# A change to a kernel

A Trainium2 kernel in raw Bass. Each change is traced through the code before it is run; then its result is given, and at the end why.

## The inputs

From the reference program:

~~~python
kernel_name = 'mk_gnn_resnorm_d2_gnn_r8_44e15b'
~~~

The reference program's inputs, by name, type and shape:

~~~text
x: float32 [6250, 128]
src: int32 [100000]
dst: int32 [100000]
edge_type_8: int32 [100000]
L0_gnn_bases: float32 [3, 4, 128, 128]
L0_gnn_comp: float32 [3, 8, 4]
L0_gnn_root: float32 [3, 128, 128]
L0_gnn_bias: float32 [3, 128]
L0_gnn_bn_weight: float32 [2, 128]
L0_gnn_bn_bias: float32 [2, 128]
L1_gnn_W_in: float32 [128, 64]
L1_gnn_b_in: float32 [64]
L1_gnn_W_out: float32 [64, 128]
L1_gnn_b_out: float32 [128]
~~~

## The kernel

This version passes the check below. Parts that the changes do not touch are left out, as marked.

~~~python
from contextlib import ExitStack
import numpy as np
import concourse.bass as bass
from concourse import mybir
ALU = mybir.AluOpType
ACT = mybir.ActivationFunctionType
F32 = mybir.dt.float32
F16 = mybir.dt.float16
BF16 = mybir.dt.bfloat16
I32 = mybir.dt.int32
N, E, D, H = 6250, 100000, 128, 64
R, BASES, LAYERS, HOPS = 8, 4, 3, 3
EPS = 1e-5
BW = 512
NB = -(-N // BW)
NP = NB * BW
NBLK = -(-N // 128)
NROW = NBLK * 128
LAST = N - (NBLK - 1) * 128
EP, EC = 125, 800
assert EP * EC == E
B = 16
Q = B // 2
NG = E // 256 + NB
NT = 2 * NG
NIT = -(-NT // B)
LAST_B = NT - B * (NIT - 1)
CH = 4
NCH = B // CH
LAST_CH = -(-LAST_B // CH)
NCHUNK = NCH * (NIT - 1) + LAST_CH
NTP = CH * NCHUNK
WB = 4
HI = BW // 128
TH = R * HI
DC = 6
DCOLS = DC * NIT * LAYERS
SB = 8
PB = 4
GROUP = 2 * 128
NODST = 1048576.0
NPAIR = R // 2
CROW = 2 * NBLK
CU = 16
CU2 = CU // 2
BY_ACT = 5
SU = 16
SH = SU // 2
EMPTY = 2048
RUNB = -(-NT // 128)
NSI = EC // SU
CUTS = (36, 43, NSI)
PAIR = 2048
# ... lines 54 to 56 left out
def fills(words):
    parts, at = [], 0
    while at < words:
        p = 128 if words - at >= 256 else (words - at) // 2
        per = min(EMPTY, (words - at) // p // 2 * 2)
        parts.append((at, p, per))
        at += p * per
    return parts
def build(nc, x, src, dst, etype, bases, comp, root, bias, bn_w, bn_b, w_in, b_in, w_out, b_out, out):
    with ExitStack() as ctx:
        def sb(name, shape, dt=F32):
            return ctx.enter_context(nc.sbuf_tensor(name, shape, dt))
        def sem(name):
            return ctx.enter_context(nc.semaphore(name))
        def dram(name, shape, dt=F32):
            return nc.dram_tensor(name, shape, dt).ap()
# ... lines 73 to 77 left out
        inv_sqrt_dram = dram("inv_sqrt", (NROW,))
        xT = sb("xT", [128, NP])
        agg = sb("agg", [128, NP])
        cur = sb("cur", [128, NP])
        bufD = sb("bufD", [128, NP])
        bufE = sb("bufE", [128, NP])
# ... lines 84 to 88 left out
        address = {k: sb(f"address_{k}", [EP, EC]) for k in ("dst", "src")}
        bucket = {k: sb(f"bucket_{k}", [128, NTP // 2], I32) for k in ("dst", "src")}
        bucket_pairs = sb("bucket_pairs", [128, NCHUNK], I32)
        moves = sb("moves", [1, 2, NB], I32)
        unsorted = sb("unsorted", [1, 1], I32)
        next_dst = sb("next_dst", [EP, 2], I32)
        weights = sb("weights", [128, R, D])
        bases_sb = sb("bases_sb", [128, BASES, D])
        comp_sb = sb("comp_sb", [128, LAYERS * R * BASES])
        root_sb = sb("root_sb", [128, LAYERS, D])
        bias_sb = sb("bias_sb", [128, LAYERS])
        bn_sb = sb("bn_sb", [128, 2, LAYERS - 1])
        w_in_sb = sb("w_in_sb", [128, H])
        w_out_sb = sb("w_out_sb", [H, D])
        b_in_sb = sb("b_in_sb", [H, 1])
        b_out_sb = sb("b_out_sb", [128, 1])
        iota = sb("iota", [128, BW])
        iota_types = sb("iota_types", [128, 3 * TH])
        iota16 = sb("iota16", [128, R * NBLK], F16)
        iota_group = sb("iota_group", [128, NTP // 2])
        ident = sb("ident", [128, 128])
        ident16 = sb("ident16", [128, 128], BF16)
        ones = sb("ones", [128, 128])
        mean_w = sb("mean_w", [128, 128])
        earlier = sb("earlier", [128, 128])
        zeros16 = sb("zeros16", [128, BW], F16)
        eps = sb("eps", [128, 1])
# ... lines 116 to 125 left out
        def part(buf, at, cols, rows=EP, dt=F32):
            v = buf[0:rows, at:at + cols]
            return v if dt is F32 else v.bitcast(dt)
# ... lines 129 to 141 left out
        AT = 4 * EC + 2 * DCOLS
        DHOT = NBLK + 1 + 128
# ... lines 144 to 153 left out
        HOT = R * NBLK + 128
# ... lines 155 to 158 left out
        AT = NB * 64
# ... lines 160 to 176 left out
        psum = ctx.enter_context(nc.psum_tensor("psum", [128, 8, 512], F32))
        edges_in, params_in, rows_in, bases_in = sem("edges_in"), sem("params_in"), sem("rows_in"), sem("bases_in")
        constants = sem("constants")
        dve_step = sem("dve_step")
# ... lines 181 to 194 left out
        deg_done, deg_out_s, inv_clear, inv_in = sem("deg_done"), sem("deg_out_s"), sem("inv_clear"), sem("inv_in")
        scale_clear, scale_in = sem("scale_clear"), sem("scale_in")
        written = {k: [sem(f"written_{k}{h}") for h in range(2)] for k in ("dst", "src")}
        slots_ready = sem("slots_ready")
        weights_ready = sem("weights_ready")
        table_mm, table_act, table_dve = sem("table_mm"), sem("table_act"), sem("table_dve")
        table_out = [sem(f"table_out{s}") for s in range(4)]
        tables_used = sem("tables_used")
        root_mm, root_kept = sem("root_mm"), sem("root_kept")
        staged = sem("staged")
        gathered = [sem(f"gathered{b}") for b in range(B)]
        sel_ready, summed, added = sem("sel_ready"), sem("summed"), sem("added")
        hot_types, types_turned, types_kept, weight_rows, norms = sem("hot_types"), sem("types_turned"), sem("types_kept"), sem("weight_rows"), sem("norms")
        var_ready, std_ready, affine_ready, act_layer = sem("var_ready"), sem("std_ready"), sem("affine_ready"), sem("act_layer")
        ln_in, ln_mean, ln_centred, ln_square = sem("ln_in"), sem("ln_mean"), sem("ln_centred"), sem("ln_square")
        ln_var, ln_std, ln_out = sem("ln_var"), sem("ln_std"), sem("ln_out")
        proj_mm, proj_kept, hop_scaled = sem("proj_mm"), sem("proj_kept"), sem("hop_scaled")
        hop_turned, hop_kept = sem("hop_turned"), sem("hop_kept")
        hop_out = [sem(f"hop_out{s}") for s in range(8)]
        agg_clear = sem("agg_clear")
        out_mm, out_biased = sem("out_mm"), sem("out_biased")
        out_turned, out_kept = sem("out_turned"), sem("out_kept")
        stored = sem("stored")
        passed = sem("passed")
        chunk = [slice(c * BW, (c + 1) * BW) for c in range(NB)]
        live = [slice(c * BW, min((c + 1) * BW, N)) for c in range(NB)]
        NXT = -(-NBLK // 4)
        HB = 7
        assert NBLK % HB == 0
        NHB = NBLK // HB
        CONVS = LAYERS + HOPS
        CONSTANTS = 14
        EMPTIES = ((edge_rows[E:2 * E, :], 2 * E), (placed["src"], 256 * NT), (placed["dst"], 2 * (128 * NT + E)))
        EMPTY_OUT = 16 * sum(len(fills(words)) for _, words in EMPTIES)
        PARAMS = 5 + LAYERS + 2 * (LAYERS - 1)
        blocks_of = [range(4 * m, min(4 * m + 4, NBLK)) for m in range(NXT)]
        def tiles(k, i, b=0):
            return NT * k + B * i + b
        def groups_of(k, i, q=0):
            return NG * k + Q * i + q
        def chunks(k, i, c=0):
            return NCHUNK * k + NCH * i + c
        def gathers(k, i, b):
            return 16 * ((NIT if b < LAST_B else NIT - 1) * k + i + 1)
        def turn_loop(engine, turn):
            with engine.Fori(0, NIT - 1) as i:
                turn(i, B)
            turn(NIT - 1, LAST_B)
        def apart(engine):
            engine.sem_inc(passed, 1)
        block = ctx.enter_context(nc.Block())
        @block.sync
        def _(sp):
            sp.dma_start(bases_sb[:, :, :], bases[0].rearrange("b i o -> i b o")).then_inc(bases_in, 16)
            sp.dma_start(comp_sb[:, :], comp.rearrange("(a l) r b -> a (l r b)", a=1).to_broadcast([128, LAYERS * R * BASES])).then_inc(bases_in, 16)
            sp.dma_start(dst_i, dst.rearrange("(p c) -> p c", p=EP)).then_inc(edges_in, 16)
            sp.dma_start(type_i, etype.rearrange("(p c) -> p c", p=EP)).then_inc(edges_in, 16)
# ... lines 252 to 255 left out
            sp.dma_start(rows[0:LAST, full, :], x[full * 128:N, :]).then_inc(rows_in, 16)
            sp.wait_ge(empty_set, 2)
            for rows_of, words in EMPTIES:
                for at, p, per in fills(words):
                    sp.dma_start(rows_of.rearrange("n w -> (n w)")[at:at + p * per].rearrange("(p n) -> p n", p=p),
                                 staging[0:p, 0:per]).then_inc(empty_out, 16)
            sp.dma_start(root_sb[:, :, :], root.rearrange("l i o -> i l o")).then_inc(params_in, 16)
            for layer in range(LAYERS):
                sp.dma_start(bias_sb[:, layer:layer + 1], bias[layer].rearrange("(o a) -> o a", a=1)).then_inc(params_in, 16)
            for layer in range(LAYERS - 1):
                sp.dma_start(bn_sb[:, 0, layer:layer + 1], bn_w[layer].rearrange("(o a) -> o a", a=1)).then_inc(params_in, 16)
                sp.dma_start(bn_sb[:, 1, layer:layer + 1], bn_b[layer].rearrange("(o a) -> o a", a=1)).then_inc(params_in, 16)
            sp.dma_start(w_in_sb[:, :], w_in).then_inc(params_in, 16)
            sp.dma_start(w_out_sb[:, :], w_out).then_inc(params_in, 16)
            sp.dma_start(b_in_sb[:, :], b_in.rearrange("(p a) -> p a", a=1)).then_inc(params_in, 16)
            sp.dma_start(b_out_sb[:, :], b_out.rearrange("(p a) -> p a", a=1)).then_inc(params_in, 16)
            def table(layer):
                for nb in range(NBLK):
                    n = NBLK * layer + nb
                    sp.wait_ge(table_act, n + 1)
                    if layer:
                        sp.wait_ge(table_dve, NBLK * (layer - 1) + nb + 1)
                    sp.dma_start(msg_table[nb * 128 * R:(nb + 1) * 128 * R, :].rearrange("(p r) d -> p (r d)", r=R),
                                 table_stage[:, n % 4, :]).then_inc(table_out[n % 4], 16)
            def load_runs(k, runs):
                for j in range(RUNB):
                    p = min(128, NT - j * 128)
                    sp.dma_start(runs[0:p, j, :, :].rearrange("p e w -> p (e w)"),
                                 placed[k][j * 128 * 128:(j * 128 + p) * 128, :].rearrange("(p e) w -> p (e w)", p=p)).then_inc(runs_in, 16)
# ... lines 285 to 305 left out
            for h in range(HI):
                sp.dma_start(inv_count[h:3 * TH:HI, 0:full * 128].rearrange("p (b n) -> p b n", n=128),
                             by_type[:, 0:full * BW].rearrange("a (b n) -> a b n", n=BW)[:, :, h * 128:(h + 1) * 128]).then_inc(inv_in, 16)
            sp.dma_start(inv_count[0:3 * TH:HI, full * 128:(full + 1) * 128], by_type[:, full * BW:NROW]).then_inc(inv_in, 16)
            for layer in range(1, LAYERS):
                sp.wait_ge(weights_ready, layer)
                sp.dma_start(bases_sb[:, :, :], bases[layer].rearrange("b i o -> i b o")).then_inc(bases_in, 16)
                table(layer)
            for h in range(2):
                sp.wait_ge(written["src"][h], 16 * SH * NSI)
            load_runs("src", late_runs)
            sp.wait_ge(deg_done, 1)
            sp.dma_start(inv_sqrt_dram.rearrange("(b n) -> b n", b=NBLK), deg_out).then_inc(deg_out_s, 16)
            sp.wait_ge(scale_clear, 1)
            sp.wait_ge(deg_out_s, 16)
            sp.dma_start(bufE[0:H, 0:NROW], inv_sqrt_dram.rearrange("(a n) -> a n", a=1).to_broadcast([H, NROW])).then_inc(scale_in, 16)
            for hop in range(HOPS):
                for m in range(NHB):
                    n = NHB * hop + m
                    sp.wait_ge(hop_kept, n + 1)
                    sp.dma_start(hop_table[m * HB * 128:(m + 1) * HB * 128, :].rearrange("(b p) d -> p b d", p=128),
                                 hop_stage[:, m, 0:HB * H].rearrange("p (b d) -> p b d", d=H)).then_inc(hop_out[m], 16)
            for m in range(NXT):
                sp.wait_ge(out_kept, m + 1)
                bl = blocks_of[m]
                nfull = sum((b + 1) * 128 <= N for b in bl)
                if nfull:
                    sp.dma_start(out[bl[0] * 128:(bl[0] + nfull) * 128, :].rearrange("(b p) d -> p b d", p=128),
                                 cur[:, m * BW:m * BW + nfull * D].rearrange("p (b d) -> p b d", d=D)).then_inc(stored, 16)
                else:
                    sp.dma_start(out[bl[0] * 128:N, :], cur[0:LAST, m * BW:m * BW + D]).then_inc(stored, 16)
            sp.wait_ge(stored, 16 * NXT)
        @block.gpsimd
        def _(pool):
# ... lines 340 to 347 left out
            g.memset(mean_w[:, :], 1.0 / D).then_inc(constants, 1)
            g.iota(iota[:, :], [[1, BW]], base=0, channel_multiplier=0, allow_small_or_imprecise_dtypes=True).then_inc(constants, 1)
            g.iota(iota16[:, :], [[1, R * NBLK]], base=0, channel_multiplier=0, allow_small_or_imprecise_dtypes=True).then_inc(constants, 1)
            g.iota(iota_group[:, :], [[1, NTP // 2]], base=0, channel_multiplier=0, allow_small_or_imprecise_dtypes=True).then_inc(constants, 1)
            g.iota(iota_types[:, :], [[0, 3], [1, TH]], base=0, channel_multiplier=0, allow_small_or_imprecise_dtypes=True).then_inc(constants, 1)
            pool.wait_ge(constants, 10)
            for m in (ident, ident16):
# ... lines 355 to 359 left out
            def place(k, first, last):
                def turn(i, peeled=False):
                    for h in range(2):
                        if not peeled:
                            pool.wait_ge(written[k][h], 16 * SH * i)
                        here = slice(h * SH, (h + 1) * SH)
                        g.tensor_copy(stage_addr[:, here], address[k][:, bass.ds(SU * i + h * SH, SH)]).then_inc(placing[k], 1)
                        g.tensor_copy(stage_pay[:, here, :], payload[k][:, bass.ds(SU * i + h * SH, SH), :]).then_inc(placing[k], 1)
                        pool.wait_ge(placing[k], 4 * i + 2 * h + 2)
                        apart(pool)
                        for c in range(h * SH, (h + 1) * SH):
                            g.indirect_dma_start(out=placed[k][0:128 * NT, :], out_offset=bass.IndirectOffsetOnAxis(ap=stage_addr[:, c:c + 1], axis=0),
                                                 in_=stage_pay[:, c, :], in_offset=None).then_inc(written[k][h], 16)
# ... lines 373 to 377 left out
            def gather(k):
                table, width = (msg_table, D) if k < LAYERS else (hop_table, H)
                def turn(i, n):
                    for b in range(n):
                        if b % CH == 0:
                            pool.wait_ge(staged, chunks(k, i, b // CH) + 1)
                        pool.wait_ge(summed, tiles(k, i, b) + 1)
                        apart(pool)
                        g.indirect_dma_start(out=msg[:, b, 0:width], out_offset=None, in_=table,
                                             in_offset=bass.IndirectOffsetOnAxis(ap=stage_idx[:, b:b + 1], axis=0)).then_inc(gathered[b], 16)
                turn_loop(pool, turn)
            def squares(n):
                for c in range(NB):
                    at = NB * n + c
                    pool.wait_ge(ln_centred, at + 1)
                    if c >= 4:
                        pool.wait_ge(ln_var, at - 3)
                    g.tensor_tensor(sel[:, c % 4, :], agg[:, chunk[c]], agg[:, chunk[c]], ALU.mult).then_inc(ln_square, 1)
            pool.wait_ge(empty_out, EMPTY_OUT)
            pool.wait_ge(places_ready, 1)
# ... lines 398 to 420 left out
        def _(act):
            a = nc.scalar
            def stage(i, c):
                a.copy(stage_idx[:, c * CH:(c + 1) * CH], slots[:, bass.ds(B * i + c * CH, CH), 0]).then_inc(staged, 1)
            def conv(k):
                if k in (0, LAYERS):
                    act.wait_ge(slots_ready, 1 if k == 0 else 2)
                for c in range(NCH):
                    if k:
                        for b in range(c * CH, (c + 1) * CH):
                            act.wait_ge(gathered[b], gathers(k - 1, NIT - 1 if b < LAST_B else NIT - 2, b))
                    stage(0, c)
                def ahead(i, n):
                    for c in range(n):
                        for b in range(c * CH, (c + 1) * CH):
                            act.wait_ge(gathered[b], gathers(k, i, b))
                        stage(i + 1, c)
                with act.Fori(0, NIT - 2) as i:
                    ahead(i, NCH)
                ahead(NIT - 2, LAST_CH)
            def count_low():
                o = R * NBLK
                act.wait_ge(keys_ready, 1)
                def half(i, h, peeled=False):
                    for u in range(CU2 * h, CU2 * h + BY_ACT):
                        last = a.activation(away[:, u, :], iota16[0:EP, 0:128], ACT.Abs, bias=dst_low[:, bass.ds(CU * i + u, 1)], scale=-1.0)
                    last.then_inc(away_ready, 1)
                    act.wait_ge(away_ready, 2 * i + h + 1)
                    if not peeled:
                        act.wait_ge(counted, CU * i + CU2 * h + BY_ACT - CU)
                    a.activation(hot[:, CU2 * h:CU2 * h + BY_ACT, o:o + 128], away[:, CU2 * h:CU2 * h + BY_ACT, :],
                                 ACT.Relu, bias=ones[0:EP, 0:1], scale=-1.0).then_inc(low_ready, 1)
                for h in range(2):
                    half(0, h, peeled=True)
# ... lines 455 to 457 left out
            def keep_types():
                act.sem_inc(types_kept, WB)
                def keep(i, c):
                    act.wait_ge(types_turned, WB + WB * i + c + 1)
                    act.wait_ge(weight_rows, WB * i + c + 1)
                    a.copy(type_rows[:, c, :], psum[0:3 * TH, 4 + c, :]).then_inc(types_kept, 1)
                with act.Fori(0, NCHUNK // WB) as i:
                    for c in range(WB):
                        keep(i, c)
                for c in range(NCHUNK % WB):
                    keep(NCHUNK // WB, c)
            def table(layer):
                for nb in range(NBLK):
                    n = NBLK * layer + nb
                    act.wait_ge(table_mm, n + 1)
                    if n >= 4:
                        act.wait_ge(table_out[n % 4], 16 * (n // 4))
                    if layer == 0:
                        a.copy(table_stage[:, n % 4, 512:1024], psum[:, 2 * (n % 3) + 1, :])
                    a.copy(table_stage[:, n % 4, 0:512], psum[:, 2 * (n % 3), :]).then_inc(table_act, 1)
            def root_part(layer):
                for c in range(NB):
                    act.wait_ge(root_mm, NB * layer + c + 1)
                    a.activation(agg[:, chunk[c]], psum[:, c % 6, :], ACT.Identity, bias=bias_sb[:, layer:layer + 1]).then_inc(root_kept, 1)
            act.wait_ge(params_in, 16 * PARAMS)
            act.wait_ge(constants, CONSTANTS)
            for m in range(NXT):
                act.wait_ge(x_turned, m + 1)
                w = len(blocks_of[m]) * 128 if m < NXT - 1 else LAST
                a.copy(xT[:, m * BW:m * BW + w], psum[:, m % 4, 0:w]).then_inc(x_kept, 1)
            act.wait_ge(empty_out, EMPTY_OUT)
            table(0)
# ... lines 490 to 494 left out
            for layer in range(LAYERS):
# ... lines 496 to 500 left out
                act.wait_ge(var_ready, layer + 1)
                a.activation(affine[:, 0:1], moments[:, 1:2], ACT.Sqrt, bias=eps[:, 0:1]).then_inc(std_ready, 1)
                act.wait_ge(affine_ready, layer + 1)
                for c in range(NB):
                    a.activation(cur[:, live[c]], agg[:, live[c]], ACT.Relu, bias=affine[:, 3:4], scale=affine[:, 2:3]).then_inc(act_layer, 1)
                table(layer + 1)
                root_part(layer + 1)
            def deviations(n):
                for c in range(NB):
                    at = NB * n + c
                    act.wait_ge(ln_var, at + 1)
                    if c >= 4:
                        act.wait_ge(ln_out, at - 3)
                    a.activation(sel[:, 4 + c % 4, :], psum[:, 4 + c % 4, :], ACT.Sqrt, bias=eps[:, 0:1]).then_inc(ln_std, 1)
            deviations(0)
            for c in range(NB):
                act.wait_ge(proj_mm, c + 1)
                a.activation(cur[0:H, chunk[c]], psum[0:H, c % 4, :], ACT.Identity, bias=b_in_sb[:, 0:1]).then_inc(proj_kept, 1)
            for hop in range(HOPS):
                for m in range(NHB):
                    act.wait_ge(hop_turned, NHB * hop + m + 1)
                    if hop:
                        act.wait_ge(hop_out[m], 16 * hop)
                    a.copy(hop_stage[:, m, 0:HB * H], psum[:, m, 0:HB * H]).then_inc(hop_kept, 1)
                conv(LAYERS + hop)
            for c in range(NB):
                act.wait_ge(out_mm, c + 1)
                a.activation(cur[:, chunk[c]], psum[:, c % 8, :], ACT.Identity, bias=b_out_sb[:, 0:1], scale=1.0 / (HOPS + 1)).then_inc(out_biased, 1)
            deviations(1)
            for m in range(NXT):
                act.wait_ge(out_turned, m + 1)
                w = len(blocks_of[m]) * D
                a.copy(cur[:, m * BW:m * BW + w], psum[:, m % 4, 0:w]).then_inc(out_kept, 1)
        @block.tensor
        def _(pe):
# ... lines 536 to 550 left out
            def edges_before(n):
                pe.wait_ge(hist_ready, n + 1)
                t.matmul(psum[0:EP, 6, 0:NB], earlier[0:EP, 0:EP], hist[:, 0:NB], start=True, stop=True)
                t.matmul(psum[:, 7, 0:NB + 1], ones[0:EP, :], hist[:, :], start=True, stop=True).then_inc(base_ready, 1)
            def count_types():
                def product(low, high, **flags):
                    return t.matmul(psum[:, 4, 0:R * NBLK], low, high, skip_group_check=True, **flags)
                product(zeros16[0:EP, 0:128], zeros16[0:EP, 0:R * NBLK], start=True, stop=False)
                with pe.Fori(0, EC // CU) as i:
                    for u in range(CU):
# ... lines 561 to 563 left out
                        product(hot[:, u, R * NBLK:R * NBLK + 128], hot[:, u, 0:R * NBLK], start=False, stop=False).then_inc(counted, 1)
                product(zeros16[0:EP, 0:128], zeros16[0:EP, 0:R * NBLK], start=False, stop=True).then_inc(counted, 1)
                pe.wait_ge(inv_found, 1)
                for j in range(NPAIR):
# ... lines 568 to 571 left out
                def turn_types(i, c):
                    pe.wait_ge(hot_types, WB * i + c + 1)
                    pe.wait_ge(types_kept, WB * i + c + 1)
                    for j in range(CH):
                        last = t.matmul(psum[0:3 * TH, 4 + c, j * 128:(j + 1) * 128], type_hot[:, c * CH + j, :],
                                        ident16[:, :], start=True, stop=True)
                    last.then_inc(types_turned, 1)
                def spread_weights(i, c):
                    pair = pe.value_load(bucket_pairs[0:1, bass.ds(WB * i + c, 1)], min_val=0, max_val=PAIR * PAIR - 1)
                    columns = (pair & (PAIR - 1), pair >> (PAIR.bit_length() - 1))
                    pe.wait_ge(types_kept, WB + WB * i + c + 1)
                    pe.wait_ge(norms, WB * i + c + 1)
                    apart(pe)
                    for j in range(CH):
                        last = t.matmul(psum[:, c, j * 128:(j + 1) * 128], type_rows[:, c, j * 128:(j + 1) * 128],
                                        inv_count_from[:, bass.ds(columns[j // 2], 128)], start=True, stop=True)
                    last.then_inc(weight_rows, 1)
# ... lines 589 to 601 left out
            def turn_runs(n, runs):
                pe.wait_ge(runs_in, 16 * RUNB * (n + 1))
                for w in range(2):
                    for j in range(RUNB):
                        p = min(128, NT - j * 128)
                        last = t.transpose(psum[:, 2 * w + j // 4, j % 4 * 128:j % 4 * 128 + p], runs[0:p, j, :, w], ident[0:p, 0:p])
                last.then_inc(runs_turned, 1)
# ... lines 609 to 621 left out
            def root_product(layer, source):
                pe.wait_ge(table_act, NBLK * (layer + 1))
                if layer:
                    pe.wait_ge(table_dve, NBLK * layer)
                for c in range(NB):
                    if c >= 6:
                        pe.wait_ge(root_kept, NB * layer + c - 5)
                    t.matmul(psum[:, c % 6, :], root_sb[:, layer, :], source[:, chunk[c]], start=True, stop=True).then_inc(root_mm, 1)
            def degree(block, low, **flags):
                return t.matmul(psum[0:NBLK, 7, 0:128], block, low, skip_group_check=True, **flags)
            def conv(k):
                width = D if k < LAYERS else H
                if k < LAYERS:
                    pe.wait_ge(root_kept, NB * (k + 1))
                def turn(i, n):
                    for b in range(n):
                        pe.wait_ge(sel_ready, tiles(k, i, b) + 1)
                        pe.wait_ge(gathered[b], gathers(k, i, b))
                        if b % 2 == 0:
                            pe.wait_ge(added, groups_of(k, i, b // 2) + 1)
                        t.matmul(psum[0:width, b // 2 % PB, :], msg[:, b, 0:width], sel[:, b % SB, :],
                                 start=b % 2 == 0, stop=b % 2 == 1).then_inc(summed, 1)
                        if k < LAYERS and b < DC:
                            pe.wait_ge(degree_ready, DC * (NIT * k + i) + b + 1)
                            u = degree_hot[:, b, :]
                            degree(u[:, 0:NBLK], u[:, NBLK + 1:NBLK + 129], start=False, stop=False).then_inc(degrees, 1)
                turn_loop(pe, turn)
            def moments_of(n):
                for c in range(NB):
                    at = NB * n + c
                    pe.wait_ge(ln_in, at + 1)
                    if c >= 4:
                        pe.wait_ge(ln_centred, at - 3)
                    t.matmul(psum[:, c % 4, :], mean_w[:, :], agg[:, chunk[c]], start=True, stop=True).then_inc(ln_mean, 1)
                for c in range(NB):
                    at = NB * n + c
                    pe.wait_ge(ln_square, at + 1)
                    if c >= 4:
                        pe.wait_ge(ln_std, at - 3)
                    t.matmul(psum[:, 4 + c % 4, :], mean_w[:, :], sel[:, c % 4, :], start=True, stop=True).then_inc(ln_var, 1)
            pe.wait_ge(x_kept, NXT)
            pe.wait_ge(weights_ready, 1)
# ... lines 664 to 675 left out
            for layer in range(LAYERS):
                conv(layer)
                if layer < LAYERS - 1:
                    pe.wait_ge(weights_ready, layer + 2)
                    table_blocks(layer + 1, cur, 0, NBLK)
                    root_product(layer + 1, cur)
            degree(zeros16[0:EP, 0:NBLK], zeros16[0:EP, 0:128], start=False, stop=True).then_inc(degrees, 1)
            pe.wait_ge(added, PB + groups_of(LAYERS, 0))
            turn_runs(1, late_runs)
            pe.wait_ge(slots_ready, 2)
            moments_of(0)
            for c in range(NB):
                pe.wait_ge(ln_out, c + 1)
                if c >= 4:
                    pe.wait_ge(proj_kept, c - 3)
                t.matmul(psum[0:H, c % 4, :], w_in_sb[:, :], xT[:, chunk[c]], start=True, stop=True).then_inc(proj_mm, 1)
            for hop in range(HOPS):
                for m in range(NHB):
                    pe.wait_ge(hop_scaled, NB * hop + min((m + 1) * HB * 128 - 1, NP - 1) // BW + 1)
                    if m == 0:
                        pe.wait_ge(proj_kept, NB)
                    for j in range(HB):
                        nb = m * HB + j
                        last = t.transpose(psum[:, m, j * H:(j + 1) * H], cur[0:H, nb * 128:(nb + 1) * 128], ident[0:H, 0:H])
                    last.then_inc(hop_turned, 1)
                pe.wait_ge(hop_kept, NHB * (hop + 1))
                conv(LAYERS + hop)
            for c in range(NB):
                pe.wait_ge(hop_scaled, NB * HOPS + c + 1)
                if c >= 8:
                    pe.wait_ge(out_biased, c - 7)
                t.matmul(psum[:, c % 8, :], w_out_sb[:, :], bufD[0:H, chunk[c]], start=True, stop=True).then_inc(out_mm, 1)
            pe.wait_ge(out_biased, NB)
            moments_of(1)
            for m in range(NXT):
                pe.wait_ge(ln_out, NB + m + 1)
                if m >= 4:
                    pe.wait_ge(out_kept, m - 3)
                for j, nb in enumerate(blocks_of[m]):
                    last = t.transpose(psum[:, m % 4, j * 128:(j + 1) * 128], xT[:, nb * 128:(nb + 1) * 128], ident[:, :])
                last.then_inc(out_turned, 1)
        @block.vector
        def _(dve):
            v = nc.vector
            steps = [0]
            def link(ins):
                steps[0] += 1
                ins.then_inc(dve_step, 1)
                dve.wait_ge(dve_step, steps[0])
            def make_weights(layer):
                dve.wait_ge(bases_in, 16 * (layer + 2))
# ... lines 727 to 817 left out
                def rank_link(ins):
                    ranked[0] += 1
                    ins.then_inc(rank_step, 1)
                    dve.wait_ge(rank_step, ranked[0])
# ... lines 822 to 828 left out
            def hot_turn(i, peeled=False):
                for u in range(CU):
                    if not peeled:
                        dve.wait_ge(counted, CU * i + u + 1 - CU)
                    last = v.tensor_scalar(hot[:, u, 0:o], iota16[0:EP, 0:o], type_block[:, bass.ds(CU * i + u, 1)], None, ALU.is_equal)
                    if u % CU2 >= BY_ACT:
                        last = v.tensor_scalar(hot[:, u, o:o + 128], iota16[0:EP, 0:128], dst_low[:, bass.ds(CU * i + u, 1)], None, ALU.is_equal)
                    last.then_inc(hot_ready, 1)
# ... lines 837 to 856 left out
            def keep_slots(k, n):
                dve.wait_ge(runs_turned, n + 1)
                if n == 0:
                    link(v.memset(slots[:, NT:NTP, 0], 0.0))
                    link(v.memset(slots[:, NT:NTP, 1], NODST))
                for h, (lo, hi) in enumerate(((0, BW), (BW, NT))):
                    link(v.tensor_copy(slots[:, lo:hi, 0], psum[:, h, 0:hi - lo]))
                    last = v.scalar_tensor_tensor(out=slots[:, lo:hi, 1].rearrange("p (g t) -> p g t", t=2),
                                                  in0=bucket[k][:, lo // 2:hi // 2].unsqueeze(2).to_broadcast([128, (hi - lo) // 2, 2]),
                                                  scalar=-float(HI), in1=psum[:, 2 + h, 0:hi - lo].rearrange("p (g t) -> p g t", t=2),
                                                  op0=ALU.mult, op1=ALU.add)
                    if h == 0:
                        link(last)
                last.then_inc(slots_ready, 1)
                dve.wait_ge(slots_ready, n + 1)
            def table(layer):
                for nb in range(NBLK):
                    n = NBLK * layer + nb
                    dve.wait_ge(table_mm, n + 1)
                    if n >= 4:
                        dve.wait_ge(table_out[n % 4], 16 * (n // 4))
                    v.tensor_copy(table_stage[:, n % 4, 512:1024], psum[:, 2 * (n % 3) + 1, :]).then_inc(table_dve, 1)
            def conv(k):
                width = D if k < LAYERS else H
                which = "dst" if k < LAYERS else "src"
                if k < LAYERS:
                    for s in range(4):
                        dve.wait_ge(table_out[s], 16 * len(range(s, NBLK * (k + 1), 4)))
                    dve.wait_ge(root_kept, NB * (k + 1))
                else:
                    for m in range(NHB):
                        dve.wait_ge(hop_out[m], 16 * (k - LAYERS + 1))
                def select(i, b):
                    dve.wait_ge(summed, B + tiles(k, i, b) + 1 - SB)
                    column = bass.ds(B * i + b, 1)
                    weight = (norm[:, column], ALU.is_equal, ALU.mult) if k < LAYERS else (None, ALU.is_equal)
                    v.tensor_scalar(sel[:, b % SB, :], iota[:, :], slots[:, column, 1], *weight).then_inc(sel_ready, 1)
                    if k < LAYERS and b < DC:
                        at = DC * (NIT * k + i) + b
                        dve.wait_ge(degrees, at + 1)
                        u = degree_hot[:, b, :]
                        v.tensor_scalar(u[:, 0:NBLK], iota16[0:EP, 0:NBLK], src_block[:, bass.ds(at, 1)], None, ALU.is_equal)
                        v.tensor_scalar(u[:, NBLK + 1:NBLK + 129], iota16[0:EP, 0:128], src_low[:, bass.ds(at, 1)], None,
                                        ALU.is_equal).then_inc(degree_ready, 1)
                def add(i, q, column):
                    dve.wait_ge(summed, B + tiles(k, i) + 2 * q + 2)
                    dve.wait_ge(added, PB + groups_of(k, i, q))
                    at = agg[0:width, bass.ds(column * HI, BW)]
                    v.tensor_tensor(at, at, psum[0:width, q % PB, :], ALU.add).then_inc(added, 1)
                def turn(i, n):
                    columns = []
                    for q in range(n // 2):
                        columns.append(dve.value_load(bucket[which][0:1, bass.ds(Q * i + q, 1)], min_val=0, max_val=(NB - 1) * 128))
                        select(i, 2 * q)
                        select(i, 2 * q + 1)
                        if q >= 2:
                            add(i, q - 2, columns[q - 2])
                    add(i, n // 2 - 2, columns[-2])
                    add(i, n // 2 - 1, columns[-1])
                turn_loop(dve, turn)
                dve.wait_ge(added, PB + groups_of(k + 1, 0))
            def edge_weights():
                def hot_types_of(i, c):
                    dve.wait_ge(types_turned, WB * i + c + 1)
                    v.tensor_tensor(type_hot[:, c * CH:(c + 1) * CH, :],
                                    type_f[:, bass.ds((WB * i + c) * CH, CH)].unsqueeze(2).to_broadcast([128, CH, 3 * TH]),
                                    iota_types[:, :].unsqueeze(1).to_broadcast([128, CH, 3 * TH]), ALU.is_equal).then_inc(hot_types, 1)
                def take(i, c):
                    dve.wait_ge(weight_rows, WB + WB * i + c + 1)
                    dve.wait_ge(norms, WB * i + c + 1)
                    for j in range(CH):
                        at = bass.ds((WB * i + c) * CH + j, 1)
                        last = v.scalar_tensor_tensor(out=unread[:, c * CH + j, :], in0=iota[:, 0:128], scalar=low_f[:, at],
                                                      in1=psum[:, c, j * 128:(j + 1) * 128], op0=ALU.is_equal, op1=ALU.mult,
                                                      accum_out=norm[:, at])
                    last.then_inc(norms, 1)
# ... lines 933 to 946 left out
            def normalise(n, other):
                base = NB * n
                for c in range(NB):
                    if n:
                        dve.wait_ge(out_biased, c + 1)
                    v.tensor_tensor(agg[:, chunk[c]], xT[:, chunk[c]], other[:, chunk[c]], ALU.add).then_inc(ln_in, 1)
                for c in range(NB):
                    dve.wait_ge(ln_mean, base + c + 1)
                    v.tensor_tensor(agg[:, chunk[c]], agg[:, chunk[c]], psum[:, c % 4, :], ALU.subtract).then_inc(ln_centred, 1)
                for c in range(NB):
                    dve.wait_ge(ln_std, base + c + 1)
                    link(v.reciprocal(sel[:, 4 + c % 4, :], sel[:, 4 + c % 4, :]))
                    v.tensor_tensor(xT[:, chunk[c]], agg[:, chunk[c]], sel[:, 4 + c % 4, :], ALU.mult).then_inc(ln_out, 1)
            keep_slots("dst", 0)
            link(v.tensor_copy(type_t, slots[:, :, 0]))
# ... lines 962 to 968 left out
            for layer in range(LAYERS):
# ... lines 970 to 972 left out
                if layer == 0:
                    v.memset(bufE[0:H, NROW:NP], 0.0).then_inc(scale_clear, 1)
                if layer == LAYERS - 1:
                    break
# ... lines 977 to 983 left out
                link(v.tensor_tensor(affine[:, 0:1], moments[:, 0:1], affine[:, 2:3], ALU.mult))
                v.tensor_tensor(affine[:, 3:4], bn_sb[:, 1, layer:layer + 1], affine[:, 0:1], ALU.subtract).then_inc(affine_ready, 1)
                table(layer + 1)
            dve.wait_ge(degrees, DC + DCOLS + 1)
            link(v.tensor_copy(deg_f, psum[0:NBLK, 7, 0:128]))
            v.tensor_scalar(deg_r, deg_f, 1.0, None, ALU.max).then_inc(deg_ready, 1)
            dve.wait_ge(root_ready, 1)
            link(v.reciprocal(deg_r, deg_r))
            v.scalar_tensor_tensor(out=deg_out, in0=deg_f, scalar=0.0, in1=deg_r, op0=ALU.is_gt, op1=ALU.mult).then_inc(deg_done, 1)
            keep_slots("src", 1)
            normalise(0, agg)
            dve.wait_ge(scale_in, 16)
            scale, total, hop_cur = bufE[0:H, :], bufD[0:H, :], cur[0:H, :]
            for c in range(NB):
                dve.wait_ge(proj_kept, c + 1)
                link(v.tensor_copy(total[:, chunk[c]], hop_cur[:, chunk[c]]))
                v.tensor_tensor(hop_cur[:, chunk[c]], hop_cur[:, chunk[c]], scale[:, chunk[c]], ALU.mult).then_inc(hop_scaled, 1)
            for hop in range(HOPS):
                link(v.memset(agg[0:H, :], 0.0))
                conv(LAYERS + hop)
                for c in range(NB):
                    link(v.tensor_tensor(hop_cur[:, chunk[c]], agg[0:H, chunk[c]], scale[:, chunk[c]], ALU.mult))
                    last = v.tensor_tensor(total[:, chunk[c]], total[:, chunk[c]], hop_cur[:, chunk[c]], ALU.add)
                    if hop < HOPS - 1:
                        link(last)
                        last = v.tensor_tensor(hop_cur[:, chunk[c]], hop_cur[:, chunk[c]], scale[:, chunk[c]], ALU.mult)
                    last.then_inc(hop_scaled, 1)
            normalise(1, cur)
_INS = ["x", "src", "dst", "edge_type_8", "L0_gnn_bases", "L0_gnn_comp", "L0_gnn_root", "L0_gnn_bias", "L0_gnn_bn_weight",
        "L0_gnn_bn_bias", "L1_gnn_W_in", "L1_gnn_b_in", "L1_gnn_W_out", "L1_gnn_b_out"]
def kernel(**inputs):
    import concourse.bacc as bacc
    from concourse.bass_utils import run_bass_kernel_spmd
    nc = bacc.Bacc("TRN2", target_bir_lowering=False, num_devices=1)
    arrays, args = {}, []
    for name in _INS:
        a = np.ascontiguousarray(inputs[name])
        arrays[f"in_{name}"] = a
        args.append(nc.dram_tensor(f"in_{name}", a.shape, mybir.dt.from_np(a.dtype), kind="ExternalInput").ap())
    args.append(nc.dram_tensor("out", (N, D), F32, kind="ExternalOutput").ap())
    build(nc, *args)
    return run_bass_kernel_spmd(nc, [arrays], core_ids=[0]).results[0]["out"]
~~~

## The check

Each version is built for the chip and then run in the instruction-level simulator with its race detector on. The run must end, and the outputs must be finite and agree with the reference within bounds. A version can fail by a data race, a semaphore race, a deadlock, NaN or inf, wrong values, a read of memory that it has not written, or a refusal by the build. The simulator fills memory that was never written with NaN and refuses most reads of bytes that still belong to an earlier tile.

## Change 1, to the kernel above

~~~diff
--- before.py
+++ after.py
@@ -98,9 +98,9 @@
         root_sb = sb("root_sb", [128, LAYERS, D])
         bias_sb = sb("bias_sb", [128, LAYERS])
         bn_sb = sb("bn_sb", [128, 2, LAYERS - 1])
-        w_in_sb = sb("w_in_sb", [128, H])
-        w_out_sb = sb("w_out_sb", [H, D])
-        b_in_sb = sb("b_in_sb", [H, 1])
+        w_in_sb = sb("w_in_sb", [128, 2 * H])
+        w_out_sb = sb("w_out_sb", [2 * H, D])
+        b_in_sb = sb("b_in_sb", [2 * H, 1])
         b_out_sb = sb("b_out_sb", [128, 1])
         iota = sb("iota", [128, BW])
         iota_types = sb("iota_types", [128, 3 * TH])
@@ -208,6 +208,7 @@
         var_ready, std_ready, affine_ready, act_layer = sem("var_ready"), sem("std_ready"), sem("affine_ready"), sem("act_layer")
         ln_in, ln_mean, ln_centred, ln_square = sem("ln_in"), sem("ln_mean"), sem("ln_centred"), sem("ln_square")
         ln_var, ln_std, ln_out = sem("ln_var"), sem("ln_std"), sem("ln_out")
+        squares_used, first_kept = sem("squares_used"), sem("first_kept")
         proj_mm, proj_kept, hop_scaled = sem("proj_mm"), sem("proj_kept"), sem("hop_scaled")
         hop_turned, hop_kept = sem("hop_turned"), sem("hop_kept")
         hop_out = [sem(f"hop_out{s}") for s in range(8)]
@@ -226,7 +227,7 @@
         CONSTANTS = 14
         EMPTIES = ((edge_rows[E:2 * E, :], 2 * E), (placed["src"], 256 * NT), (placed["dst"], 2 * (128 * NT + E)))
         EMPTY_OUT = 16 * sum(len(fills(words)) for _, words in EMPTIES)
-        PARAMS = 5 + LAYERS + 2 * (LAYERS - 1)
+        PARAMS = 8 + LAYERS + 2 * (LAYERS - 1)
         blocks_of = [range(4 * m, min(4 * m + 4, NBLK)) for m in range(NXT)]
         def tiles(k, i, b=0):
             return NT * k + B * i + b
@@ -265,9 +266,11 @@
             for layer in range(LAYERS - 1):
                 sp.dma_start(bn_sb[:, 0, layer:layer + 1], bn_w[layer].rearrange("(o a) -> o a", a=1)).then_inc(params_in, 16)
                 sp.dma_start(bn_sb[:, 1, layer:layer + 1], bn_b[layer].rearrange("(o a) -> o a", a=1)).then_inc(params_in, 16)
-            sp.dma_start(w_in_sb[:, :], w_in).then_inc(params_in, 16)
-            sp.dma_start(w_out_sb[:, :], w_out).then_inc(params_in, 16)
-            sp.dma_start(b_in_sb[:, :], b_in.rearrange("(p a) -> p a", a=1)).then_inc(params_in, 16)
+            for half in range(2):
+                here = slice(half * H, (half + 1) * H)
+                sp.dma_start(w_in_sb[:, here], w_in).then_inc(params_in, 16)
+                sp.dma_start(w_out_sb[here, :], w_out).then_inc(params_in, 16)
+                sp.dma_start(b_in_sb[here, :], b_in.rearrange("(p a) -> p a", a=1)).then_inc(params_in, 16)
             sp.dma_start(b_out_sb[:, :], b_out.rearrange("(p a) -> p a", a=1)).then_inc(params_in, 16)
             def table(layer):
                 for nb in range(NBLK):
@@ -318,8 +321,13 @@
             sp.dma_start(inv_sqrt_dram.rearrange("(b n) -> b n", b=NBLK), deg_out).then_inc(deg_out_s, 16)
             sp.wait_ge(scale_clear, 1)
             sp.wait_ge(deg_out_s, 16)
-            sp.dma_start(bufE[0:H, 0:NROW], inv_sqrt_dram.rearrange("(a n) -> a n", a=1).to_broadcast([H, NROW])).then_inc(scale_in, 16)
+            def load_scale():
+                sp.dma_start(bufE[0:H, 0:NROW], inv_sqrt_dram.rearrange("(a n) -> a n", a=1).to_broadcast([H, NROW])).then_inc(scale_in, 16)
+            load_scale()
             for hop in range(HOPS):
+                if hop == HOPS - 1:
+                    sp.wait_ge(squares_used, 1)
+                    load_scale()
                 for m in range(NHB):
                     n = NHB * hop + m
                     sp.wait_ge(hop_kept, n + 1)
@@ -513,9 +521,11 @@
                         act.wait_ge(ln_out, at - 3)
                     a.activation(sel[:, 4 + c % 4, :], psum[:, 4 + c % 4, :], ACT.Sqrt, bias=eps[:, 0:1]).then_inc(ln_std, 1)
             deviations(0)
+            act.wait_ge(deg_out_s, 16)
             for c in range(NB):
                 act.wait_ge(proj_mm, c + 1)
-                a.activation(cur[0:H, chunk[c]], psum[0:H, c % 4, :], ACT.Identity, bias=b_in_sb[:, 0:1]).then_inc(proj_kept, 1)
+                a.activation(cur[0:H, chunk[c]], psum[0:H, c % 4, :], ACT.Identity, bias=b_in_sb[0:H, 0:1]).then_inc(proj_kept, 1)
+                a.activation(bufD[H:2 * H, chunk[c]], psum[H:2 * H, c % 4, :], ACT.Identity, bias=b_in_sb[H:2 * H, 0:1]).then_inc(first_kept, 1)
             for hop in range(HOPS):
                 for m in range(NHB):
                     act.wait_ge(hop_turned, NHB * hop + m + 1)
@@ -687,13 +697,13 @@
             for c in range(NB):
                 pe.wait_ge(ln_out, c + 1)
                 if c >= 4:
-                    pe.wait_ge(proj_kept, c - 3)
-                t.matmul(psum[0:H, c % 4, :], w_in_sb[:, :], xT[:, chunk[c]], start=True, stop=True).then_inc(proj_mm, 1)
+                    pe.wait_ge(first_kept, c - 3)
+                t.matmul(psum[:, c % 4, :], w_in_sb[:, :], xT[:, chunk[c]], start=True, stop=True).then_inc(proj_mm, 1)
             for hop in range(HOPS):
                 for m in range(NHB):
                     pe.wait_ge(hop_scaled, NB * hop + min((m + 1) * HB * 128 - 1, NP - 1) // BW + 1)
-                    if m == 0:
-                        pe.wait_ge(proj_kept, NB)
+                    if hop == 0 and m == 0:
+                        pe.wait_ge(first_kept, NB)
                     for j in range(HB):
                         nb = m * HB + j
                         last = t.transpose(psum[:, m, j * H:(j + 1) * H], cur[0:H, nb * 128:(nb + 1) * 128], ident[0:H, 0:H])
@@ -704,7 +714,7 @@
                 pe.wait_ge(hop_scaled, NB * HOPS + c + 1)
                 if c >= 8:
                     pe.wait_ge(out_biased, c - 7)
-                t.matmul(psum[:, c % 8, :], w_out_sb[:, :], bufD[0:H, chunk[c]], start=True, stop=True).then_inc(out_mm, 1)
+                t.matmul(psum[:, c % 8, :], w_out_sb[:, :], bufD[:, chunk[c]], start=True, stop=True).then_inc(out_mm, 1)
             pe.wait_ge(out_biased, NB)
             moments_of(1)
             for m in range(NXT):
@@ -993,21 +1003,30 @@
             keep_slots("src", 1)
             normalise(0, agg)
             dve.wait_ge(scale_in, 16)
-            scale, total, hop_cur = bufE[0:H, :], bufD[0:H, :], cur[0:H, :]
+            scale, sums, scaled, edge_sums = bufE[0:H, :], bufD[0:H, :], cur[0:H, :], agg[0:H, :]
             for c in range(NB):
                 dve.wait_ge(proj_kept, c + 1)
-                link(v.tensor_copy(total[:, chunk[c]], hop_cur[:, chunk[c]]))
-                v.tensor_tensor(hop_cur[:, chunk[c]], hop_cur[:, chunk[c]], scale[:, chunk[c]], ALU.mult).then_inc(hop_scaled, 1)
+                v.tensor_tensor(scaled[:, chunk[c]], scaled[:, chunk[c]], scale[:, chunk[c]], ALU.mult).then_inc(hop_scaled, 1)
+            v.tensor_tensor(scale, scale, scale, ALU.mult).then_inc(dve_step, 1)
+            steps[0] += 1
             for hop in range(HOPS):
-                link(v.memset(agg[0:H, :], 0.0))
+                link(v.memset(edge_sums, 0.0))
                 conv(LAYERS + hop)
-                for c in range(NB):
-                    link(v.tensor_tensor(hop_cur[:, chunk[c]], agg[0:H, chunk[c]], scale[:, chunk[c]], ALU.mult))
-                    last = v.tensor_tensor(total[:, chunk[c]], total[:, chunk[c]], hop_cur[:, chunk[c]], ALU.add)
-                    if hop < HOPS - 1:
-                        link(last)
-                        last = v.tensor_tensor(hop_cur[:, chunk[c]], hop_cur[:, chunk[c]], scale[:, chunk[c]], ALU.mult)
-                    last.then_inc(hop_scaled, 1)
+                if hop == HOPS - 1:
+                    break
+                for c in range(NB):
+                    v.tensor_tensor(scaled[:, chunk[c]], edge_sums[:, chunk[c]], scale[:, chunk[c]], ALU.mult).then_inc(hop_scaled, 1)
+                if hop == 0:
+                    link(v.tensor_copy(sums, edge_sums))
+                else:
+                    link(v.tensor_tensor(sums, sums, edge_sums, ALU.add))
+                if hop == HOPS - 2:
+                    dve.wait_ge(hop_scaled, NB * HOPS)
+                    dve.sem_inc(squares_used, 1)
+            dve.wait_ge(scale_in, 32)
+            for c in range(NB):
+                link(v.tensor_tensor(sums[:, chunk[c]], sums[:, chunk[c]], edge_sums[:, chunk[c]], ALU.add))
+                v.tensor_tensor(sums[:, chunk[c]], sums[:, chunk[c]], scale[:, chunk[c]], ALU.mult).then_inc(hop_scaled, 1)
             normalise(1, cur)
 _INS = ["x", "src", "dst", "edge_type_8", "L0_gnn_bases", "L0_gnn_comp", "L0_gnn_root", "L0_gnn_bias", "L0_gnn_bn_weight",
         "L0_gnn_bn_bias", "L1_gnn_W_in", "L1_gnn_b_in", "L1_gnn_W_out", "L1_gnn_b_out"]
~~~

### Trace

1. The diff, hunk by hunk.
- Hunk 1: `w_in_sb` becomes [128,128], `w_out_sb` [128,128], `b_in_sb` [128,1].
- Hunk 2: new semaphores `squares_used`, `first_kept`.
- Hunk 3: `PARAMS` goes from 12 to 15.
- Hunk 4: three parameter DMAs become six, one per half.
- Hunk 5: `load_scale()` runs a second time before hop 2, after `squares_used >= 1`; `bufE[0:H, 0:NROW]`, `scale_in`.
- Hunk 6: ACT waits `deg_out_s >= 16` and copies `psum[64:128, c % 4]` into `bufD[64:128]`, raising `first_kept`.
- Hunk 7: the projection matmul writes 128 partitions; two PE waits move from `proj_kept` to `first_kept`.
- Hunk 8: the output matmul reads `bufD[:, chunk[c]]`, K = 128.
- Hunk 9: DVE squares `scale` in place, accumulates raw `edge_sums` in `bufD[0:64]`, scales at the end after `scale_in >= 32`.

2. Parameter count. DMAs on `params_in`: root 1, bias 3, bn 4, halves 6, `b_out` 1, total 15. `PARAMS = 8 + 3 + 4 = 15`. The six destinations are disjoint and each source shape matches ([128,64], [64,128], [64,1]). SBUF grows by 256 bytes per partition for `w_in_sb`; the total cannot be formed from the printed lines.

3. Arithmetic. With s the scale and h0 the projection, the old code gave total = h0 + s·E1 + s·E2 + s·E3, and gathered `hop_cur` = s·s·E. The new code gathers `edge_sums * scale` with scale = s², and forms (E1+E2+E3)·s in `bufD[0:64]`. The K = 128 matmul with `w_out` stacked twice gives W^T(sums) + W^T(h0). Padded columns 6272..6655 of `bufE` stay 0 after squaring. Only rounding differs.

4. Operand legality. The new activation has input, bias and output all starting at partition 64. PSUM outputs are [128,512] fp32, one bank. The new DVE ops have both SBUF inputs at partition 0 and a free size of NP = 6656. ACT waiting on `deg_out_s`, which one SP DMA raises by 16, depends only on `deg_done`, raised before `normalise(0, agg)`, so it adds no cycle.

5. Projection banks. For c = 4 PE waits `first_kept >= 1` before overwriting bank 0; for c = 12, `first_kept >= 9` (c = 8, bank 0). Does this also cover the first activation's read of `psum[0:64]`? Both run on ACT, whose queue the Trainium skill (PSUM — Partial Sum Buffer) calls strict FIFO, and the `first_kept` activation is issued second. The hop 0 transposes wait `first_kept >= 13`. For hops 1 and 2 the removed wait `proj_kept >= 13` was already met. This closes.

6. `bufD[64:128]`. Earlier occupants are defined in lines left out, so their users cannot be listed; the added wait on `deg_out_s` covers the DMA that reads `deg_out`. All 13 chunks are written before the output matmul, since PE passed `first_kept >= 13`. `bufD[0:64]` is first written whole by `link(v.tensor_copy(sums, edge_sums))` at hop 0.

7. `hop_scaled` counts. Projection 13, hop 0 to 26, hop 1 to 39, final loop to 52. PE in hop 2 waits up to 26 + 13 = 39; the output loop waits 40..52. `dve.wait_ge(hop_scaled, NB * HOPS)` is 39, met after hop 1's products. `dve_step`: the squaring adds 1 and `steps[0] += 1`, so the next `link` waits for both it and the memset. Counts agree.

8. Second `load_scale`. SP waits `squares_used >= 1`, raised after DVE waited `hop_scaled >= 39`, so every read of s² has completed, and the squaring completed at the `dve_step` wait. DVE reads again only after `scale_in >= 32`. The first DMA had landed before DVE passed `scale_in >= 16`, which precedes `squares_used`, so 16 and 32 each have one meaning. SP then waits `hop_kept`, which does not depend on the reload; no cycle.

9. The squaring against its DVE neighbours. The loop before it issues, for c = 0..12, `v.tensor_tensor(scaled[:, chunk[c]], scaled[:, chunk[c]], scale[:, chunk[c]], ALU.mult).then_inc(hop_scaled, 1)`, which reads `bufE[0:64, chunk[c]]`. The next instruction is `v.tensor_tensor(scale, scale, scale, ALU.mult)`, which writes all of `bufE[0:64]`. What orders the write after the reads? Between them DVE waits only on `proj_kept`, an ACT counter; there is no wait on `hop_scaled >= 13` and no `link`. This is a write after a read on one engine with no semaphore. The Trainium skill (VectorE: DVE Perf Modes) calls the drain a start-to-start gap and not a visibility fence; its measured stale cases are reads after writes, and on a write after a read it does not say. Physically the squaring reaches chunk 12 (columns 6144..6655) last, well after the c = 12 product began, but no line states that order.

10. The memset against hop 0's products. After `conv(3)`, the 13 products read `edge_sums` without links, then `link(v.tensor_copy(sums, edge_sums))` waits for the copy alone, then hop 1's `link(v.memset(edge_sums, 0.0))` overwrites. The products were issued before an instruction whose completion was awaited on the same FIFO queue. In the old code the last reader of `agg` per chunk was itself linked. This pair rests on queue order plus one awaited later instruction, which is stronger than step 9. At hop 1 the wait `hop_scaled >= 39` closes it outright.

11. Is an unwaited same-engine write after read new to this kernel? In the old hop 2 loop, the add reads `hop_cur[chunk c]` and the next product writes chunk c+1, disjoint. In `normalise`, overwrites of `xT` and `sel` follow waits on `ln_std`, which descend from the readers' completion. The final `normalise(1, cur)` writes `agg` after `out_biased`, downstream of the linked adds. The printed code thus guards each such pair, and the author spends `dve.wait_ge(hop_scaled, NB * HOPS)` on a write after read of `bufE` at hop 1, by SP's reload; the pair in step 9 has no counterpart.

12. Final loop and PE hazards. The add for chunk c is linked before the multiply of chunk c, and follows `conv`'s closing wait on `added`. DVE rewrites `cur[0:64]` after `conv`, which waited `hop_out[m]`, downstream of the transposes that read it. ACT's later write to `cur` follows `out_mm`, after `hop_scaled >= 40`. These close.

13. Weighing. Counts, shapes, values and cross-engine orders hold. The one access pair with no semaphore is the in-place squaring of `bufE[0:64]` directly behind the products that read it, present on every schedule and met at the start of the hop phase; step 10's pair ranks below it as possible. If the detector treats the FIFO queue as ordering a write after a read, the version passes. Since step 11 found every comparable pair guarded, the forecast is a data race on `bufE`, by a narrow margin.

Verdict before the run: it fails with a data race (chance of passing: 45 in 100).

### Result

The version failed with a data race.

~~~text
RaceCondition: Single-core race (core 0)
WRITE(bufE) without proper synchronization with prior op READ(bufE) which is DVE instruction #8062, but this WRITE is only synchronized with DVE instructions through #8061.
Prior Instruction I-10717 : DVE TensorTensor wait:S[proj_kept]>=1 out=[dt.float32@cur_set:[[6656, 64], [1, 512]]] in=[dt.float32@cur_set:[[6656, 64], [1, 512]], dt.float32@bufE_set:[[6656, 64], [1, 512]]] op=AluOpType.mult  update:S[hop_scaled]++1
Current Instruction I-10742 : DVE TensorTensor out=[dt.float32@bufE_set:[[6656, 64], [1, 6656]]] in=[dt.float32@bufE_set:[[6656, 64], [1, 6656]], dt.float32@bufE_set:[[6656, 64], [1, 6656]]] op=AluOpType.mult  update:S[dve_step]++1
~~~

## Trying a fix

Step 9 found this fault: #8062 is the `c = 0` product reading `bufE`, and the squaring I-10742 writes it while synchronized only through #8061. The squaring needs `hop_scaled >= NB`, the 13 products' own count. No other printed pair needs the same mend.

~~~diff
--- before.py
+++ after.py
@@ -1008,4 +1008,5 @@
                 dve.wait_ge(proj_kept, c + 1)
                 v.tensor_tensor(scaled[:, chunk[c]], scaled[:, chunk[c]], scale[:, chunk[c]], ALU.mult).then_inc(hop_scaled, 1)
+            dve.wait_ge(hop_scaled, NB)
             v.tensor_tensor(scale, scale, scale, ALU.mult).then_inc(dve_step, 1)
             steps[0] += 1
~~~

The 13 products alone raise `hop_scaled` before the squaring, so the wait for 13 covers every read of `bufE` and cannot deadlock. Later increments are issued behind it, and `dve_step` keeps its count. What remains is a second fault hidden behind the first: step 10's memset, which the awaited `tensor_copy` should cover, the reload of `bufE`, or an occupant of `bufD[64:128]` in left-out lines. These risks are small beside the direct cure. Chance of passing: 86 in 100.

The patched version passed the check.

The pass confirms that `dve.wait_ge(hop_scaled, NB)` cures the fault in the simulator, though the patched version was not run on a chip. It orders the squaring behind all 13 readers and leaves the change whole. The run also shows that the checker accepts the `memset` after hop 0's products and the second `load_scale()`. No further printed place needs mending.

## Why change 1 failed

The deciding rule comes from the message: on DVE a write after a read needs a semaphore wait that covers the reader or a later DVE compute instruction, or an explicit drain, and queue order alone does not count. The `proj_kept` waits in front of the products do not cover them. The kernel before the change needed nothing here, because its printed hop phase only read `scale` once `scale_in` had been awaited.

Harm on a chip is unsettled. The Trainium skill (VectorE: DVE Perf Modes) says that the next DVE op does not start until the pipe empties, but also that an op which is not held starts earlier, and its measured stale cases are reads after writes.

The trace in hindsight. Step 9 decided it, with the missing wait on `hop_scaled >= 13`. It discussed chunk 12, while the message names chunk 0.

Step 4's "depends only on `deg_done`" is false as worded, since SP also waits on `written["src"]` before that DMA. Its conclusion stands, because `keep_slots("src", 1)` already needs the loads behind those waits. Step 4 also gives the new DVE ops a free size of 6656, but those that take `chunk[c]` cover 512 columns each.

The result settles step 13's doubt: the detector does not accept queue order alone. Step 10's pair, the memset after hop 0's products, stands unchanged in the patched version, so the checker accepts the linked copy between them. Steps 2 and 6 rested in part on left-out lines.

To carry over. When a change adds a DVE write, in place or not, to bytes that earlier DVE instructions read, check that before the write DVE has an explicit drain, or waits on those readers' semaphore, on a later DVE compute instruction's completion (not a `sem_inc` or nop), or on a count that another engine raises only after one of these; waits on another engine's counter that precedes the readers do not cover them.
